# Dilated attention: score matmuls split into 32-row array tiles, with parity-masked operands replacing the per-head masks

A Trainium2 kernel in raw Bass, reviewed for correctness before it was run.

## The reference

~~~python
import numpy as np
import os as _os
import jax
import jax.numpy as jnp
def _softmax(x, axis=-1):
    return jax.nn.softmax(x, axis=axis)
def _gelu(x):
    return jax.nn.gelu(x, approximate=True)
def _silu(x):
    return jax.nn.silu(x)
def _sigmoid(x):
    return jax.nn.sigmoid(x)
def _layernorm(x, axis=-1, eps=1e-05):
    m = jnp.mean(x, axis=axis, keepdims=True)
    v = jnp.var(x, axis=axis, keepdims=True)
    return (x - m) / jnp.sqrt(v + eps)
def _scatter_add(tgt, idx, src, axis=0):
    return tgt.at[idx].add(src)
def _segment_sum(src, seg, n):
    return jax.ops.segment_sum(src, seg, n)
kernel_name = 'mk_seq_postln_d2_jaxref_r4_1f0b2b'
def setup_inputs(seed: int=0):
    np.random.seed(seed)
    _w = jnp.asarray
    def _L0_attn_setup():
        import jax, jax.numpy as jnp
        import numpy as np
        D_MODEL = 256
        NUM_HEADS = 16
        HEAD_DIM = D_MODEL // NUM_HEADS
        DILATION = 2
        SEGMENT = 256
        OFFSET = 0
        key = jax.random.key(seed)
        x = jax.random.normal(key, (4, 2048, D_MODEL), dtype=jnp.float32)
        return {'x': x}
    _L0_attn_in = _L0_attn_setup()
    def _L0_ffn_setup():
        import jax, jax.numpy as jnp
        import numpy as np
        B, S, DIM, FFN, E = (4, 512, 256, 1024, 8)
        key = jax.random.key(seed)
        k0, k1, k2, k3 = jax.random.split(key, 4)
        scale = 0.02
        return {'hidden_states': jax.random.normal(k0, (B, S, DIM), jnp.float32), 'router_w': jax.random.normal(k1, (DIM, E), jnp.float32) * scale, 'router_b': jnp.zeros((E,), jnp.float32), 'w1': jax.random.normal(k2, (E, DIM, 2 * FFN), jnp.float32) * scale, 'w2': jax.random.normal(k3, (E, FFN, DIM), jnp.float32) * scale}
    _L0_ffn_in = _L0_ffn_setup()
    def _L1_attn_setup():
        import jax, jax.numpy as jnp
        import numpy as np
        EPS = 1e-06
        key = jax.random.key(seed)
        kx, kw = jax.random.split(key)
        B, L, D = (4, 2048, 256)
        x = jax.random.normal(kx, (B, L, D), dtype=jnp.float32)
        W = jax.random.normal(kw, (D, 3 * D), dtype=jnp.float32) * 0.02
        return {'x': x, 'W': W}
    _L1_attn_in = _L1_attn_setup()
    def _L1_ffn_setup():
        import jax, jax.numpy as jnp
        import numpy as np
        B, M, D = (4, 512, 256)
        N, P = (64, 32)
        key = jax.random.key(seed)
        k1, k2, k3, k4 = jax.random.split(key, 4)
        x = jax.random.normal(k1, (B, M, D), dtype=jnp.float32)
        phi = jax.random.normal(k2, (D, N, P), dtype=jnp.float32) * (1.0 / np.sqrt(D))
        W = jax.random.normal(k3, (N, D, D), dtype=jnp.float32) * (1.0 / np.sqrt(D))
        b = jax.random.normal(k4, (N, D), dtype=jnp.float32) * 0.01
        return {'x': x, 'phi': phi, 'W': W, 'b': b}
    _L1_ffn_in = _L1_ffn_setup()
    _d = {'L0_attn_x': _L0_attn_in['x'], 'L0_ffn_router_w': _L0_ffn_in['router_w'], 'L0_ffn_router_b': _L0_ffn_in['router_b'], 'L0_ffn_w1': _L0_ffn_in['w1'], 'L0_ffn_w2': _L0_ffn_in['w2'], 'L1_attn_W': _L1_attn_in['W'], 'L1_ffn_phi': _L1_ffn_in['phi'], 'L1_ffn_W': _L1_ffn_in['W'], 'L1_ffn_b': _L1_ffn_in['b']}
    _x0 = _d['L0_attn_x']
    _d['L0_attn_x'] = jax.random.normal(jax.random.fold_in(jax.random.key(seed), 1), (4, 1024, 256), dtype=_x0.dtype)
    del _x0
    return _d
def reference(L0_attn_x, L0_ffn_router_w, L0_ffn_router_b, L0_ffn_w1, L0_ffn_w2, L1_attn_W, L1_ffn_phi, L1_ffn_W, L1_ffn_b):
    def _L0_attn_ref(x):
        import jax, jax.numpy as jnp
        import numpy as np
        D_MODEL = 256
        NUM_HEADS = 16
        HEAD_DIM = D_MODEL // NUM_HEADS
        DILATION = 2
        SEGMENT = 256
        OFFSET = 0
        b, n, d = x.shape
        n_seg = n // SEGMENT
        k = SEGMENT // DILATION
        local_idx = OFFSET + DILATION * jnp.arange(k)
        global_idx = SEGMENT * jnp.arange(n_seg)[:, None] + local_idx[None, :]
        xs = x[:, global_idx, :]
        qh = xs.reshape(b, n_seg, k, NUM_HEADS, HEAD_DIM)
        scale = 1.0 / jnp.sqrt(jnp.asarray(HEAD_DIM, dtype=xs.dtype))
        scores = jnp.einsum('bsqhd,bskhd->bshqk', qh, qh) * scale
        attn = jax.nn.softmax(scores, axis=-1)
        seg_out = jnp.einsum('bshqk,bskhd->bsqhd', attn, qh)
        a_os = seg_out.reshape(b, n_seg * k, d)
        idx = jnp.broadcast_to(global_idx.reshape(-1), (b, n_seg * k))
        a_denoms = a_os.sum(axis=-1)
        def mix(o_b, den_b, idx_b):
            sums = jnp.zeros((n,), o_b.dtype).at[idx_b].add(den_b)
            alphas = den_b / sums[idx_b]
            return jnp.zeros((n, d), o_b.dtype).at[idx_b].add(o_b * alphas[:, None])
        return jax.vmap(mix)(a_os, a_denoms, idx)
    def _L0_ffn_ref(hidden_states, router_w, router_b, w1, w2):
        import jax, jax.numpy as jnp
        import numpy as np
        B, S, DIM, FFN, E = (4, 512, 256, 1024, 8)
        b, s, d = hidden_states.shape
        x = hidden_states.reshape(-1, d)
        logits = x @ router_w + router_b
        route = jax.nn.softmax(logits, axis=1)
        max_prob = jnp.max(route, axis=1, keepdims=True)
        max_ind = jnp.argmax(route, axis=1)
        out = jnp.zeros_like(x)
        num_experts = w1.shape[0]
        for e in range(num_experts):
            h = x @ w1[e]
            a, g = jnp.split(h, 2, axis=1)
            y = jax.nn.silu(a) * g @ w2[e]
            out = jnp.where((max_ind == e)[:, None], y, out)
        out = out * max_prob
        return out.reshape(b, s, d)
    def _L1_attn_ref(x, W):
        import jax, jax.numpy as jnp
        import numpy as np
        EPS = 1e-06
        D = x.shape[-1]
        qkv = x @ W
        q, k, v = jnp.split(qkv, 3, axis=-1)
        q = jax.nn.elu(q) + 1.0
        k = jax.nn.elu(k) + 1.0
        KV = jnp.einsum('bld,blh->bhd', k, v)
        k_sum = k.sum(axis=1)
        Z = 1.0 / (jnp.einsum('bld,bd->bl', q, k_sum) + EPS)
        V = jnp.einsum('bld,bhd,bl->blh', q, KV, Z)
        return V
    def _L1_ffn_ref(x, phi, W, b):
        import jax, jax.numpy as jnp
        import numpy as np
        B, M, D = (4, 512, 256)
        N, P = (64, 32)
        logits = jnp.einsum('bmd,dnp->bmnp', x, phi)
        dispatch = jax.nn.softmax(logits, axis=0)
        bsz, m, n, p = logits.shape
        combine = jax.nn.softmax(logits.reshape(bsz, m, n * p), axis=-1).reshape(bsz, m, n, p)
        slots = jnp.einsum('bmd,bmnp->bnpd', x, dispatch)
        y = jnp.einsum('bnpd,nde->bnpe', slots, W) + b[None, :, None, :]
        out = jnp.einsum('bnpd,bmnp->bmd', y, combine)
        return out
    x = L0_attn_x
    x = _layernorm(x + _L0_attn_ref(x), axis=-1)
    x = _layernorm(x + _L0_ffn_ref(x, L0_ffn_router_w, L0_ffn_router_b, L0_ffn_w1, L0_ffn_w2), axis=-1)
    x = _layernorm(x + _L1_attn_ref(x, L1_attn_W), axis=-1)
    x = _layernorm(x + _L1_ffn_ref(x, L1_ffn_phi, L1_ffn_W, L1_ffn_b), axis=-1)
    return x
_drawn_inputs = setup_inputs
def setup_inputs(seed=0):
    import zlib
    import numpy as np
    out = dict(_drawn_inputs(seed))
    spreads = {'L0_ffn_router_b': (0.0, 0.8)}
    factors = {'L0_ffn_router_w': 8.0, 'L0_ffn_w1': 7.904, 'L0_ffn_w2': 8.0, 'L1_ffn_b': 64.0}
    for name, (base, spread) in spreads.items():
        noise = np.random.default_rng([zlib.crc32(name.encode()), seed]).standard_normal(out[name].shape)
        drawn = base * np.exp(spread * noise) if base else spread * noise
        out[name] = jnp.asarray(drawn.astype(out[name].dtype))
    for name, factor in factors.items():
        out[name] = (out[name] * factor).astype(out[name].dtype)
    return out
~~~

## The kernel before

This version passed the check below.

Parts that the change does not touch are left out, as marked.

~~~python
from contextlib import ExitStack
import concourse.bass as bass
from concourse import mybir
ALU = mybir.AluOpType
ACT = mybir.ActivationFunctionType
X = mybir.AxisListType.X
F32 = mybir.dt.float32
F32R = mybir.dt.float32r
BF16 = mybir.dt.bfloat16
I32 = mybir.dt.int32
P = 128
B, S, D = 4, 1024, 256
KD = D // P
SEG = 256
NSEG = B * S // SEG
NT = B * S // P
TB = NT // B
NH, HD = 16, 16
UH = 4
UPS = NH // UH
HG = P // HD // UH
PH = 2 * UH
NE, FF = 8, 1024
SLOTS = NT + NE - 1
LN_EPS = 1e-5
def wait(eng, sem, count):
    if not isinstance(count, int) or count > 0:
        eng.wait_ge(sem, count)
def stages(step, lag, period, fresh, draining):
    k = step - lag
# ... lines 31 to 33 left out
def norm_steps(v, link, stats, mean, rstd, var, tmp, magic):
    link(v.tensor_tensor(mean, stats[:, :, 1], stats[:, :, 4], ALU.add),
         v.tensor_tensor(var, stats[:, :, 1], stats[:, :, 4], ALU.subtract),
         v.tensor_tensor(tmp, stats[:, :, 2], stats[:, :, 5], ALU.add))
    link(v.tensor_scalar(mean, mean, 0.5, None, ALU.mult),
         v.scalar_tensor_tensor(var, var, 0.25, var, ALU.mult, ALU.mult),
         v.tensor_scalar(tmp, tmp, 1.0 / D, LN_EPS, ALU.mult, ALU.add))
    link(v.tensor_tensor(var, var, tmp, ALU.add))
    link(v.tensor_scalar(magic, var.bitcast(I32), 1, None, ALU.logical_shift_right))
    link(v.tensor_scalar(rstd.bitcast(I32), magic, -1.0, 1597463007.0, ALU.mult, ALU.add))
    for _ in range(3):
        link(v.tensor_tensor(tmp, rstd, rstd, ALU.mult))
        link(v.scalar_tensor_tensor(tmp, tmp, -0.5, var, ALU.mult, ALU.mult))
        link(v.scalar_tensor_tensor(rstd, tmp, 1.5, rstd, ALU.add, ALU.mult))
NORM_LINKS = 18
class Scope:
    def __init__(self, nc, ctx, tag):
        self.nc, self.ctx, self.tag = nc, ctx, tag
    def sb(self, name, shape, dt=F32):
        return self.ctx.enter_context(self.nc.sbuf_tensor(f"{self.tag}_{name}", shape, dt))
    def ps(self, name, shape, dt=F32):
        return self.ctx.enter_context(self.nc.psum_tensor(f"{self.tag}_{name}", shape, dt))
    def sem(self, name):
        return self.ctx.enter_context(self.nc.semaphore(f"{self.tag}_{name}"))
def constants(nc, ctx, held, c):
    c["ident"] = Scope(nc, ctx, "const").sb("ident", [P, P])
    m = Scope(nc, held, "const")
    c["headmask"] = m.sb("headmask", [P, HG * UH])
    c["pick_raw"] = m.sb("pick_raw", [2 * PH, PH // 2, P])
    c["pick"] = m.sb("pick", [2 * PH, PH // 2, P], F32R)
# ... lines 64 to 70 left out
    c["iota_p"] = m.sb("iota_p", [P, 1])
    c["filled"] = m.sem("filled")
CONSTANT_STEPS = 28
def fill_constants(nc, c, pool):
    filled = c["filled"]
    g = nc.gpsimd
    n = 0
    for key, value in (("ident", 0.0), ("headmask", 1.0), ("pick_raw", 0.0), ("parity", 0.0), ("ones", 1.0), ("tri", 1.0)):
        g.memset(c[key][:], value).then_inc(filled, 1)
        n += 1
    g.iota(c["iota_r"][:], [[1, P]], base=0, channel_multiplier=0, allow_small_or_imprecise_dtypes=True).then_inc(filled, 1)
    g.iota(c["iota_s"][:], [[1, SLOTS + 1]], base=0, channel_multiplier=0, allow_small_or_imprecise_dtypes=True).then_inc(filled, 1)
    g.iota(c["iota_t"][:], [[1, NT]], base=0, channel_multiplier=0, allow_small_or_imprecise_dtypes=True).then_inc(filled, 1)
    g.iota(c["iota_p"][:], [[1, 1]], base=0, channel_multiplier=1, allow_small_or_imprecise_dtypes=True).then_inc(filled, 1)
    g.iota(c["eidx"][:], [[1, NE]], base=-NE, channel_multiplier=0, allow_small_or_imprecise_dtypes=True).then_inc(filled, 1)
    n += 5
    pool.wait_ge(filled, n)
    g.affine_select(out=c["ident"][:], in_=c["ident"][:], compare_op=ALU.not_equal, fill=1.0,
                    base=0, pattern=[[-1, P]], channel_multiplier=1).then_inc(filled, 1)
    g.affine_select(out=c["tri"][:], in_=c["tri"][:], compare_op=ALU.is_gt, fill=0.0,
                    base=0, pattern=[[1, P]], channel_multiplier=-1).then_inc(filled, 1)
    g.affine_select(out=c["headmask"][:], in_=c["headmask"][:], compare_op=ALU.is_ge, fill=0.0,
                    base=0, pattern=[[-HD, HG * UH]], channel_multiplier=1).then_inc(filled, 1)
    n += 3
    for i in range(PH):
        picks = (("pick_raw", i // 2 * PH + i % 2, [[-2, PH // 2], [0, P]]),) if i < 4 else ()
        for key, base, pattern in picks + (("parity", 2 * i, [[-1, 2]]),):
            g.affine_select(out=c[key][:], in_=c[key][:], compare_op=ALU.not_equal, fill=1.0,
                            base=-base, pattern=pattern, channel_multiplier=1).then_inc(filled, 1)
            n += 1
        pool.wait_ge(filled, n)
    g.affine_select(out=c["headmask"][:], in_=c["headmask"][:], compare_op=ALU.is_ge, fill=0.0,
                    base=HD - 1, pattern=[[HD, HG * UH]], channel_multiplier=-1).then_inc(filled, 1)
    pool.wait_ge(filled, n + 1)
    g.tensor_copy(c["pick"][:], c["pick_raw"][:]).then_inc(filled, 1)
    pool.wait_ge(filled, n + 2)
    assert n + 2 == CONSTANT_STEPS
def dilated_attention(nc, c, x_dram, x1, stats, weights):
    NSTEP = NSEG * 2
    AW = 2 * HD
    ctx = ExitStack()
    m = Scope(nc, ctx, "att")
    with ctx:
        xe = [m.sb(f"xe{i}", [P, D]) for i in range(2)]
        xaug = [m.sb(f"xaug{i}", [P, NH, AW]) for i in range(2)]
        xT = [m.sb(f"xT{i}", [P, KD, P]) for i in range(2)]
        xm = [m.sb(f"xm{i}", [P, UH, P]) for i in range(UPS)]
        prob = [m.sb(f"prob{i}", [P, UH, P]) for i in range(UPS)]
        mx = [m.sb(f"mx{i}", [P, PH]) for i in range(2)]
        negmax = [m.sb(f"negmax{i}", [P, 2 * PH], F32R) for i in range(2)]
        shift = [m.sb(f"shift{i}", [2 * PH, 2, P], F32R) for i in range(2)]
        outT = [m.sb(f"outT{i}", [P, UPS, P]) for i in range(2)]
        rden = [m.sb(f"rden{i}", [P, NH]) for i in range(2)]
        heads = [m.sb(f"heads{i}", [P, D]) for i in range(2)]
        small = [m.sb(f"small{i}", [P, 4]) for i in range(2)]
        psS = [m.ps(f"psS{i}", [P, UH, P]) for i in range(UPS)]
        psT = m.ps("psT", [P, KD, P])
        psM = m.ps("psM", [2 * PH, P])
        psOT = m.ps("psOT", [P, UPS, P])
        psO = m.ps("psO", [P, UPS, P])
        loaded, aug_ready, xT_raw, xT_ready, xm_ready = (m.sem(s) for s in ("loaded", "aug_ready", "xT_raw", "xT_ready", "xm_ready"))
        scored, max_ready, hi_ready, negmax_ready, max_turned, shift_ready, shifted, prob_ready = (
            m.sem(s) for s in ("scored", "max_ready", "hi_ready", "negmax_ready", "max_turned", "shift_ready", "shifted", "prob_ready"))
        out_raw, outT_ready, out_turned, rden_ready, heads_ready, fin, ones_set = (
            m.sem(s) for s in ("out_raw", "outT_ready", "out_turned", "rden_ready", "heads_ready", "fin", "ones_set"))
        even_loaded = [m.sem(f"even_loaded{i}") for i in range(2)]
        block = ctx.enter_context(nc.Block())
        def pair(i, k, lag):
            if isinstance(i, int) and not 0 <= i * 4 + k - lag < NSTEP:
                return None
            return i * 4 + (k - lag), (k - lag) % 2
        def segment(i, k, lag):
            if (k - lag) % 2 or isinstance(i, int) and not 0 <= i * 4 + k - lag < NSTEP:
                return None
            return i * 2 + (k - lag) // 2, (k - lag) // 2 % 2
        def steps(eng, step, last):
            for i in range(2):
                for k in range(4):
                    step(i, k)
            with eng.Fori(2, NSTEP // 4 - 1) as i:
                for k in range(4):
                    step(i, k)
            for k in range(4 + last):
                step(NSTEP // 4 - 1 + k // 4, k % 4)
        @block.sync
        def _(sp):
            src = x_dram.rearrange("b (g p w) d -> p (b g) (w d)", p=P, w=2)
            dst = x1[:].rearrange("p (g w) d -> p g (w d)", w=2)
            def load(i, segs):
                wait(sp, loaded, i * 16)
                sp.dma_start(dst[:, bass.ds(segs[0], 2), :], src[:, bass.ds(segs[0], 2), :]).then_inc(loaded, 16)
                for q in range(2):
                    if not isinstance(i, int):
                        sp.wait_ge(xT_raw, i * 2 + (q - 1))
                    sp.dma_start(xe[q][:], src[:, bass.ds(segs[q], 1), 0:D].rearrange("p a d -> p (a d)")).then_inc(even_loaded[q], 16)
            load(0, (0, 1))
            weights.load(sp, 0)
            with sp.Fori(1, NSEG // 2) as i:
                load(i, (sp.snap(i * 2), sp.snap(i * 2 + 1)))
        @block.gpsimd
        def _(pool):
            def masks(i):
                for k in range(2 * UPS):
                    q, g = divmod(k, UPS)
                    half, part = divmod(g, HG)
                    if g == 0:
                        wait(pool, xT_ready, i * 2 + (q + 1))
                    wait(pool, scored, i * 8 + (k - UPS + 1))
                    nc.gpsimd.tensor_tensor(
                        xm[g][:], xT[q][:, half, :].unsqueeze(1).to_broadcast([P, UH, P]),
                        c["headmask"][:, part * UH:(part + 1) * UH].unsqueeze(2).to_broadcast([P, UH, P]),
                        ALU.mult).then_inc(xm_ready, 1)
            fill_constants(nc, c, pool)
            masks(0)
            with pool.Fori(1, NSEG // 2) as i:
                masks(i)
        @block.tensor
        def _(pe):
            def score(i, k, n):
                at = pair(i, k, 0)
                if at is None:
                    return
                p, half = at
                u, g, q = p * 2 + n, half * 2 + n, k // 2
                wait(pe, xm_ready, u + 1)
                wait(pe, prob_ready, u - (UPS - 1))
                nc.tensor.matmul(psS[g][:].rearrange("p a b -> p (a b)"), xT[q][:, half, :],
                                 xm[g][:].rearrange("p a b -> p (a b)"), start=True, stop=True).then_inc(scored, 1)
            def turn_max(i, k):
                at = pair(i, k, 1)
                if at is None:
                    return
                p, half = at
                wait(pe, negmax_ready, p + 1)
                wait(pe, shift_ready, p)
                nc.tensor.transpose(psM[:], negmax[half][:].bitcast(F32), c["ident"][:]).then_inc(max_turned, 1)
            def add_max(i, k):
                at = pair(i, k, 1)
                if at is None:
                    return
                p, half = at
                wait(pe, shift_ready, p + 1)
                for a in range(2):
                    g = half * 2 + a
                    for n in range(UH // 2):
                        last = nc.tensor.matmul(psS[g][:, 2 * n:2 * n + 2, :].rearrange("p a t -> p (a t)"), c["pick"][:, a * (UH // 2) + n, :],
                                                shift[half][:].rearrange("p a t -> p (a t)"), start=False, stop=True,
                                                skip_group_check=True)
                    last.then_inc(shifted, 1)
            def gather(i, k):
                at = pair(i, k, 2)
                if at is None:
                    return
                p, half = at
                seg, q = i * 2 + (k - 2) // 2, (k - 2) // 2 % 2
                wait(pe, prob_ready, p * 2 + 2)
                if half == 0:
                    wait(pe, aug_ready, seg + 1)
                    wait(pe, outT_ready, seg)
                for g in (half * 2, half * 2 + 1):
                    for j in range(UH):
                        last = nc.tensor.matmul(psOT[j * AW:(j + 1) * AW, g, :], xaug[q][:, g * UH + j, :], prob[g][:, j, :],
                                                start=True, stop=True)
                last.then_inc(out_raw, 1)
            def turn_out(i, k):
                at = segment(i, k, 4)
                if at is None:
                    return
                seg, q = at
                wait(pe, outT_ready, seg + 1)
                wait(pe, heads_ready, seg)
                for g in range(UPS):
                    last = nc.tensor.transpose(psO[:, g, :], outT[q][:, g, :], c["ident"][:])
                last.then_inc(out_turned, 1)
            def turn_x(seg, q, loads):
                wait(pe, even_loaded[q], loads * 16)
                wait(pe, xT_ready, seg)
                for half in range(KD):
                    last = nc.tensor.transpose(psT[:, half, :], xe[q][:, half * P:(half + 1) * P], c["ident"][:])
                last.then_inc(xT_raw, 1)
            def step(i, k):
                score(i, k, 0)
                turn_max(i, k)
                score(i, k, 1)
                gather(i, k)
                add_max(i, k)
                at = segment(i, k, -2)
                if at is not None:
                    turn_x(*at, i + 1 + (k + 2) // 4)
                turn_out(i, k)
            pe.wait_ge(c["filled"], CONSTANT_STEPS)
            turn_x(0, 0, 1)
            steps(pe, step, 5)
        @block.scalar
        def _(act):
            def high(i, k):
                at = pair(i, k, 0)
                if at is None:
                    return
                p, half = at
                wait(act, max_ready, p * 2 + 2)
                wait(act, max_turned, p - 1)
                nc.scalar.activation(negmax[half][:, 0:PH], mx[half][:], ACT.Copy, scale=-1.0).then_inc(hi_ready, 1)
            def exponent(i, k):
                at = pair(i, k, 1)
                if at is None:
                    return
                p, half = at
                for n in range(2):
                    g = half * 2 + n
                    wait(act, shifted, p * 2 + (n + 1))
                    wait(act, out_raw, p - 1)
                    nc.scalar.activation(prob[g][:], psS[g][:], ACT.Exp, scale=HD ** -0.5).then_inc(prob_ready, 1)
            def keep_out(i, k):
                at = segment(i, k, 3)
                if at is None:
                    return
                seg, q = at
                wait(act, out_raw, seg * 2 + 2)
                wait(act, out_turned, seg - 1)
                nc.scalar.activation(outT[q][:], psOT[:], ACT.Copy).then_inc(outT_ready, 1)
            def augment(seg, q, loads):
                act.wait_ge(loaded, loads * 16)
                wait(act, out_raw, seg * 2 - 2)
                nc.scalar.activation(xaug[q][:, :, 0:HD],
                                     x1[:, bass.ds(seg * 2, 1), :].rearrange("p a (h d) -> p (a h) d", d=HD),
                                     ACT.Copy).then_inc(aug_ready, 1)
            def keep_x(seg, q):
                wait(act, xT_raw, seg + 1)
                wait(act, scored, (seg - 1) * UPS)
                nc.scalar.activation(xT[q][:], psT[:], ACT.Copy).then_inc(xT_ready, 1)
            def step(i, k):
                high(i, k)
                exponent(i, k)
                at = segment(i, k, -2)
                if at is not None:
                    keep_x(*at)
                keep_out(i, k)
                at = segment(i, k, -1)
                if at is not None:
                    augment(*at, i + 1 + (k + 1) // 4)
            keep_x(0, 0)
            act.wait_ge(ones_set, 4)
            augment(0, 0, 1)
            steps(act, step, 4)
        @block.vector
        def _(dve):
            v = nc.vector
            dve.wait_ge(c["filled"], CONSTANT_STEPS)
            for q in range(2):
                v.memset(xaug[q][:, :, HD:HD + 1], 1.0).then_inc(ones_set, 1)
                v.memset(xaug[q][:, :, HD + 1:AW], 0.0).then_inc(ones_set, 1)
            def maximum(i, k, n):
                at = pair(i, k, 0)
                if at is None:
                    return
                p, half = at
                wait(dve, scored, p * 2 + (n + 1))
                wait(dve, hi_ready, p - 1)
                wait(dve, negmax_ready, p - 1)
                v.tensor_reduce(mx[half][:, n * UH:(n + 1) * UH], psS[half * 2 + n][:], X, ALU.max).then_inc(max_ready, 1)
            def spread(i, k):
                at = pair(i, k, 1)
                if at is None:
                    return
                p, half = at
                wait(dve, max_turned, p + 1)
                wait(dve, shifted, p * 2 - 2)
                v.tensor_tensor(shift[half][:], psM[:].unsqueeze(1).to_broadcast([2 * PH, 2, P]),
                                c["parity"][:].unsqueeze(2).to_broadcast([2 * PH, 2, P]), ALU.mult).then_inc(shift_ready, 1)
            def low(i, k):
                at = pair(i, k, 0)
                if at is None:
                    return
                p, half = at
                wait(dve, hi_ready, p + 1)
                v.scalar_tensor_tensor(negmax[half][:, PH:2 * PH], mx[half][:], -1.0, negmax[half][:, 0:PH].bitcast(F32),
                                       ALU.mult, ALU.subtract).then_inc(negmax_ready, 1)
            def divide(i, k):
                at = segment(i, k, 5)
                if at is None:
                    return
                seg, q = at
                o = psO[:].rearrange("p g (j d) -> p (g j) d", d=AW)
                wait(dve, out_turned, seg + 1)
                wait(dve, heads_ready, seg - 1)
                v.reciprocal(rden[q][:].unsqueeze(2), o[:, :, HD:HD + 1]).then_inc(rden_ready, 1)
                wait(dve, rden_ready, seg + 1)
                wait(dve, fin, seg * 4 - 4)
                v.tensor_tensor(heads[q][:].rearrange("p (h d) -> p h d", d=HD), o[:, :, 0:HD],
                                rden[q][:].unsqueeze(2).to_broadcast([P, NH, HD]), ALU.mult).then_inc(heads_ready, 1)
            def total(i, k):
                at = segment(i, k, 5)
# ... lines 364 to 367 left out
                wait(dve, heads_ready, seg + 1)
                v.tensor_reduce(den, heads[q][:], X, ALU.add).then_inc(fin, 1)
                row_stats(seg, 1)
                wait(dve, fin, seg * 4 + 1)
                v.reciprocal(rec, den).then_inc(fin, 1)
            def finish(i, k):
# ... lines 374 to 379 left out
                wait(dve, fin, seg * 4 + 2)
                v.tensor_tensor(alpha, den, rec, ALU.mult).then_inc(fin, 1)
                wait(dve, fin, seg * 4 + 3)
                wait(dve, aug_ready, seg + 1)
                v.scalar_tensor_tensor(row, heads[q][:], alpha, row, ALU.mult, ALU.add).then_inc(fin, 1)
            def row_stats(seg, w):
                v.bn_stats(stats[:, bass.ds(seg * 2 + w, 1), :].rearrange("p a d -> p (a d)"),
# ... lines 387 to 404 left out
NCOL = SLOTS + 1
def normalise_and_route(nc, c, x1, stats, router_w, router_b, x1_dram, route, weights):
    ctx = ExitStack()
    m = Scope(nc, ctx, "route")
    XB = 3
    GT = 4
    with ctx:
# ... lines 412 to 426 left out
        PADT = NT // 2
# ... lines 428 to 467 left out
        def _(pe):
            def turn(i):
                wait(pe, kept, i * 2 + 2)
                wait(pe, xT_ready, i - XB + 1)
                for a in range(2):
                    for k in range(KD):
                        last = nc.tensor.transpose(psX[i % XB][:, a, k, :], x1[:, 2 * i + a, k * P:(k + 1) * P], c["ident"][:])
                last.then_inc(turned, 1)
            def score(g):
                wait(pe, xT_ready, g * 2 + 2)
                wait(pe, scores_ready, g - 1)
                for k in range(KD):
                    last = nc.tensor.matmul(psL[g % 2][:], rw[:, k, :], xT[g % 2][:, k].rearrange("p a t -> p (a t)"),
                                            start=k == 0, stop=k == KD - 1)
                last.then_inc(scored, 1)
            def turn_back(g):
                wait(pe, scores_ready, g + 1)
# ... lines 485 to 497 left out
            nc.tensor.matmul(psA.rearrange("p t e -> p (t e)"), c["tri"][:], onehot[:].rearrange("p t e -> p (t e)"),
                             start=True, stop=True).then_inc(counted, 1)
            nc.tensor.matmul(psB.rearrange("p t e -> p (t e)"), c["ones"][:], onehot[:].rearrange("p t e -> p (t e)"),
                             start=True, stop=True).then_inc(counted, 1)
            pe.wait_ge(tables_ready, 3)
            for t in range(NT):
# ... lines 504 to 506 left out
        def _(act):
            weights.divide_high(act, 0)
            def out(g):
                act.wait_ge(scored, g + 1)
                wait(act, routed, g - 1)
                nc.scalar.activation(logit_t[g % 2][:], psL[g % 2][:], ACT.Copy).then_inc(scores_ready, 1)
            for i in range(NT // 2):
                g = i // 2
                act.wait_ge(turned, i + 1)
                wait(act, scored, g - 1)
                nc.scalar.activation(xT[g % 2][:, :, i % 2 * 2:i % 2 * 2 + 2, :].rearrange("p k a t -> p a k t"),
                                     psX[i % XB][:], ACT.Copy).then_inc(xT_ready, 1)
                if i % 2 == 1 and g > 0:
                    out(g - 1)
# ... lines 521 to 525 left out
        def _(dve):
# ... lines 527 to 534 left out
            for t in range(NT):
                v.tensor_scalar(x1[:, t, :], x1[:, t, :], mean[:, t:t + 1], rstd[:, t:t + 1], ALU.subtract, ALU.mult).then_inc(kept, 1)
            dve.wait_ge(w_loaded, 32)
            dve.wait_ge(routed, NT // GT)
# ... lines 539 to 585 left out
            v.tensor_tensor(rows1[:], prow[:].unsqueeze(2).to_broadcast([P, NT, P]),
                            c["iota_r"][:].unsqueeze(1).to_broadcast([P, NT, P]), ALU.is_equal).then_inc(tables_ready, 1)
            link(v.tensor_tensor(slots1[:], ptile[:].unsqueeze(2).to_broadcast([P, NT, NCOL]),
                                 c["iota_s"][:].unsqueeze(1).to_broadcast([P, NT, NCOL]), ALU.is_equal))
            v.tensor_scalar(ids[:, :, 0:NCOL], slots1[:], c["iota_p"][:], None, ALU.mult).then_inc(tables_ready, 1)
            v.tensor_tensor(ids[:, :, NCOL:], slots1[:], c["iota_t"][:].unsqueeze(2).to_broadcast([P, NT, NCOL]),
                            ALU.mult).then_inc(tables_ready, 1)
            link(v.tensor_tensor(past[:], c["iota_s"][:].unsqueeze(2).to_broadcast([P, NCOL, NE - 1]),
                                 ends[:, 0:NE - 1].unsqueeze(1).to_broadcast([P, NCOL, NE - 1]), ALU.is_ge))
# ... lines 595 to 605 left out
NB = 512
FK = FF // P
class Weights:
# ... lines 609 to 635 left out
    def divide(self, pool, e):
        g, n = self.nc.gpsimd, 4 * e
        for loaded, raw, hi, lo in self.parts():
            flat = raw[:].rearrange("p k f -> p (k f)")
            pool.wait_ge(loaded, 16 * (e + 1))
            g.tensor_tensor(hi[:, e % 2, :], flat, self.zero[:].to_broadcast([P, flat.shape[1]]), ALU.add).then_inc(self.split, 1)
            pool.wait_ge(self.split, n + 1)
            g.tensor_tensor(lo[:, e % 2, :], flat, hi[:, e % 2, :].bitcast(F32), ALU.subtract).then_inc(self.split, 1)
            n += 2
def experts(nc, c, w, route, x1_dram, ys_dram):
    ctx = ExitStack()
    m = Scope(nc, ctx, "moe")
    with ctx:
# ... lines 649 to 689 left out
        def _(pool):
# ... lines 691 to 695 left out
            for slot in range(SLOTS):
                gather(slot)
            nc.gpsimd.memset(w.zero[:], 0.0).then_inc(w.zeroed, 1)
            pool.wait_ge(w.zeroed, 1)
            for e in range(2, NE):
# ... lines 701 to 790 left out
        def _(dve):
            v = nc.vector
            def step(s, q):
# ... lines 794 to 799 left out
                if live(t):
                    dve.wait_ge(silu_ready, t + 1)
                    dve.wait_ge(g_ready, t + 1)
                    wait(dve, h_turned, t)
                    v.tensor_tensor(hs[:], psH[:, 2:4, :].rearrange("p a b -> p (a b)"), act_a[:], ALU.mult).then_inc(hs_ready, 1)
                t = s
                if live(t):
# ... lines 807 to 813 left out
EPS = 1e-6
N, PS = 64, 32
NP = N * PS
BLK = 256
NBLK = NP // BLK
NPB = BLK // PS
MC = TB
CH = NP // P
MB = 4
def linear_attention(nc, c, route, x1_dram, ys_dram, w_dram, phi_dram, x, ph, pl):
    LAG = 2
    KB = 4
    ctx = ExitStack()
    m = Scope(nc, ctx, "lin")
    with ctx:
# ... lines 829 to 865 left out
        NQ = KD * 2
        PC = 256
        PARTS = KD * NP // PC
        PARTS_PER_ROW = 1
# ... lines 870 to 874 left out
        def _(sp):
            rows = x1_dram.rearrange("(t p) d -> p t d", p=P)
            sp.dma_start(w_raw[:], w_dram.rearrange("(k p) f -> p k f", p=P)).then_inc(w_loaded, 16)
            for b in range(B):
                if b == 2:
                    sp.dma_start(phi[:], phi_dram.rearrange("(k p) n s -> p k (n s)", p=P)).then_inc(phi_loaded, 16)
                if b == 1:
                    sp.wait_ge(gathered[TB - 1], 16)
                sp.dma_start(x[:, b * TB:(b + 1) * TB, :], rows[:, b * TB:(b + 1) * TB, :]).then_inc(x_loaded[b], 16)
        @block.gpsimd
        def _(pool):
# ... lines 886 to 1034 left out
        def _(dve):
# ... lines 1036 to 1042 left out
            def root(which, ready):
                norm_steps(v, link, stats[which][:], mean[which][:], rstd[which][:], var[:], tmp[:], magic[:])
                v.scalar_tensor_tensor(drop[which][:], mean[which][:], -1.0, rstd[which][:], ALU.mult, ALU.mult).then_inc(ready, 1)
            def residual(s, j):
                t = s * TB + j
                dve.wait_ge(gathered[t if s == 0 else TB - 1 + s], 16 if s == 0 else 16 * TB)
                dve.wait_ge(x_loaded[s], 16)
                wait(dve, normed, s * TB)
                v.scalar_tensor_tensor(xb[:, j, :], yg[:, t, :], route["prob"][:, t:t + 1], x[:, t, :], ALU.mult, ALU.add).then_inc(summed, 1)
                if j > 0:
                    moments(t - 1, j - 1)
# ... lines 1054 to 1065 left out
            def query(s, i):
# ... lines 1067 to 1070 left out
                v.scalar_tensor_tensor(qT[:, chunk, half * NB:(half + 1) * NB], qe[g % 3][:], 1.0, qr[g % 3][:],
                                       ALU.min, ALU.add).then_inc(q_ready, 1)
            def keys(s, j):
                t = s * TB + j
                wait(dve, added, t - KB + 1)
                wait(dve, kv_read, 3 * t + 2)
                v.scalar_tensor_tensor(kk[t % KB][:], ke[t % KB][:], 1.0, kr[t % KB][:], ALU.min, ALU.add).then_inc(k_ready, 1)
            def invert(s, j):
                t = s * TB + j
# ... lines 1080 to 1082 left out
            def output(s, j):
                t = s * TB + j
                wait(dve, z_ready, t + 1)
                if j == 0:
                    wait(dve, finished, s * TB)
                v.scalar_tensor_tensor(xo[:, j, :], psO[t % 2][:, 0:D], z[t % 2][:, 1:2], x[:, t, :], ALU.mult, ALU.add).then_inc(o_ready, 1)
            def output_moments(s, j):
                wait(dve, o_ready, s * TB + j + 1)
# ... lines 1091 to 1124 left out
            for j in range(TB // 2, TB):
                v.tensor_scalar(x[:, (B - 1) * TB + j, :], xo[:, j, :], mean[1][:, j:j + 1], rstd[1][:, j:j + 1],
                                ALU.subtract, ALU.mult).then_inc(finished, 1)
def dispatch(nc, c, ph, pl, x, rowmax, w_dram, b_dram, l_dram, y_dram):
    LAG = 2
    ctx = ExitStack()
    m = Scope(nc, ctx, "disp")
    with ctx:
# ... lines 1133 to 1152 left out
        HALF = NPB // 2
        EVAC = LAG - 1
        y_step = {4: 0, 5: 1}
        l_bank = (0, 1, 0, 1, 0, 0, 0, 1)
        Y_BANK = 1
        PIECES, AT_ONCE = NT // 2, 4
        def pieces(step):
            return range(step * AT_ONCE, min((step + 1) * AT_ONCE, PIECES))
        def piece_bank(g):
            return psS[g % 4 // 2][:, g % 2 * 2:g % 2 * 2 + 2, :].rearrange("p a (k t) -> p a k t", k=KD)
        def piece(part, g):
            b = g % 2 * 2
            return part[:].rearrange("p k (b j t) -> p b k j t", b=B, j=TB)[:, b:b + 2, :, g // 2, :]
# ... lines 1166 to 1197 left out
        def _(pe):
            def turn(g):
# ... lines 1200 to 1204 left out
                last.then_inc(turned, 1)
            def score(k, mc):
                g = k * MC + mc
                if isinstance(k, int) and k == 0:
# ... lines 1209 to 1268 left out
        def _(act):
# ... lines 1270 to 1277 left out
            def step(k, mc, fresh=False, draining=False):
# ... lines 1279 to 1289 left out
                if mc == EVAC and not fresh:
                    wait(act, gone, k * MC)
                    for kd in range(KD):
                        nc.scalar.activation(slots[:, kd].rearrange("p n b s -> p b n s"),
                                             psS[kd][:].rearrange("p b (n s) -> p b n s", s=PS), ACT.Copy).then_inc(slots_ready, 1)
                if not draining:
                    wait(act, less, 2 * g + 2)
# ... lines 1297 to 1304 left out
        def _(pool):
            def step(k, mc):
                g = k * MC + mc
                wait(pool, exp_ready, g + 1)
                nc.gpsimd.tensor_tensor(s2[:], e[mc % 4][:, 0:2, :], e[mc % 4][:, 2:4, :], ALU.add).then_inc(pair_sum, 1)
                wait(pool, pair_sum, g + 1)
                nc.gpsimd.tensor_tensor(rs[mc % 2][:], s2[:, 0, :], s2[:, 1, :], ALU.add).then_inc(sum_ready, 1)
                wait(pool, rsum_ready, g + 1)
                nc.gpsimd.tensor_tensor(e[mc % 4][:], e[mc % 4][:], rs[mc % 2][:].unsqueeze(1).to_broadcast([P, B, BLK]),
                                        ALU.mult).then_inc(share_ready, 1)
            for mc in range(MC):
                step(0, mc)
# ... lines 1317 to 1320 left out
        def _(dve):
# ... lines 1322 to 1327 left out
            def copy_y(k, h):
# ... lines 1329 to 1331 left out
                v.tensor_tensor(yb[:], psL[Y_BANK][:], bt[:, h * HALF:(h + 1) * HALF, :],
                                ALU.add).then_inc(y_ready, 1)
            def invert(g, mc):
                wait(dve, sum_ready, g + 1)
# ... lines 1336 to 1368 left out
def combine(nc, c, x, rowmax, l_dram, y_dram, out_dram):
    LAG = 2
    QS = CH // 4
    STEPS = TB * QS
    LB = 4
    EB = 4
    ctx = ExitStack()
    m = Scope(nc, ctx, "comb")
    with ctx:
# ... lines 1378 to 1399 left out
        FIRST_SPLIT = 2 * QS
        HT = TB // 2
# ... lines 1402 to 1425 left out
        def _(pool):
# ... lines 1427 to 1429 left out
            for b in range(1, B):
                pool.wait_ge(y_loaded, b * 16 + 16)
                for ch in range(CH):
                    cols = slice(ch * D, (ch + 1) * D)
                    wait(pool, gone, (b - 1) * STEPS)
                    g_.tensor_tensor(yh[:, b % 2, cols], y_in[:, ch, :], zero[:].to_broadcast([P, D]), ALU.add).then_inc(y_split, 1)
                    pool.wait_ge(y_split, FIRST_SPLIT + ((b - 1) * CH + ch) * 2 + 1)
                    g_.tensor_tensor(yl[:, b % 2, cols], y_in[:, ch, :], yh[:, b % 2, cols].bitcast(F32), ALU.subtract).then_inc(y_split, 1)
        @block.tensor
        def _(pe):
            def turn(b, s):
# ... lines 1441 to 1447 left out
                last.then_inc(turned, 1)
            def contract(b, s, odd):
                j, q = divmod(s, QS)
                wait(pe, lo_ready, b * STEPS + (s + 1))
# ... lines 1452 to 1462 left out
                last.then_inc(gone, 1)
            def step(b, s, odd, odd_before, fresh=False, draining=False):
                if not draining:
                    turn(b, s)
# ... lines 1467 to 1508 left out
        def _(dve):
            v = nc.vector
            v.tensor_reduce(negtop[:], rowmax[:], X, ALU.max).then_inc(top_ready, 1)
            dve.wait_ge(top_ready, 1)
            v.tensor_scalar(negtop[:], negtop[:], -1.0, None, ALU.mult).then_inc(top_ready, 1)
            def row(t):
                return x[:, bass.ds(t, 1), :].rearrange("p a d -> p (a d)")
            def collect(b, j):
# ... lines 1517 to 1519 left out
                wait(dve, gone, b * STEPS + (j + 1) * QS)
                v.scalar_tensor_tensor(xo[:, j, :], psO[j % 2][:, 0:D], rden[:, j % 2:j % 2 + 1], row(t), ALU.mult, ALU.add).then_inc(summed, 1)
                wait(dve, summed, t + 1)
                v.bn_stats(stats[:, j, :], xo[:, j, :]).then_inc(stat, 1)
            def norm(b, h):
# ... lines 1525 to 1533 left out
                for a in range(HT):
                    v.tensor_scalar(row(t0 + a), xo[:, h * HT + a, :], mean[:, a:a + 1], rstd[:, a:a + 1], ALU.subtract, ALU.mult).then_inc(normed, 1)
            def step(b, s, fresh=False):
                wait(dve, hi_ready, b * STEPS + (s + 1))
# ... lines 1538 to 1556 left out
def program(nc, x_in, router_w, router_b, w1, w2, w_attn, phi, w_slot, b_slot, out):
    x1_dram = nc.dram_tensor("x1_rows", [NT * P, D], F32, kind="Internal").ap()
    ys_dram = nc.dram_tensor("sorted_y", [SLOTS * P, D], F32, kind="Internal").ap()
    l_dram = nc.dram_tensor("logits", [NT, P, NP], F32, kind="Internal").ap()
    y_dram = nc.dram_tensor("slot_y", [B, N, PS, D], F32, kind="Internal").ap()
# ... lines 1562 to 1582 left out
def kernel(L0_attn_x, L0_ffn_router_w, L0_ffn_router_b, L0_ffn_w1, L0_ffn_w2, L1_attn_W, L1_ffn_phi, L1_ffn_W, L1_ffn_b):
# ... lines 1584 to 1590 left out
    for name, value in given.items():
        a = np.ascontiguousarray(value)
        arrays[f"in_{name}"] = a
        args.append(nc.dram_tensor(f"in_{name}", a.shape, mybir.dt.from_np(a.dtype), kind="ExternalInput").ap())
    args.append(nc.dram_tensor("out", (B, S, D), F32, kind="ExternalOutput").ap())
# ... lines 1596 to 1598 left out
~~~

## The change

The change cuts the GpSimd masking work and the size of the score matmuls. Instead of four masked copies of `xT` per group, GpSimd makes one copy for even heads and one for odd heads, using a `[P, 2]` `oddness` mask derived on VectorE from `headmask`. Each head's score is then a K=32 matmul over the row strip that holds its pair of heads. The strips are issued in the order (0, 2), then (1, 3), so that neighbouring row tiles write different PSUM banks.

~~~diff
--- before.py
+++ after.py
@@ -113,9 +113,10 @@
     with ctx:
         xe = [m.sb(f"xe{i}", [P, D]) for i in range(2)]
         xaug = [m.sb(f"xaug{i}", [P, NH, AW]) for i in range(2)]
         xT = [m.sb(f"xT{i}", [P, KD, P]) for i in range(2)]
-        xm = [m.sb(f"xm{i}", [P, UH, P]) for i in range(UPS)]
+        xm = [m.sb(f"xm{i}", [P, KD, 2, P]) for i in range(2)]
+        oddness = m.sb("oddness", [P, 2])
         prob = [m.sb(f"prob{i}", [P, UH, P]) for i in range(UPS)]
         mx = [m.sb(f"mx{i}", [P, PH]) for i in range(2)]
         negmax = [m.sb(f"negmax{i}", [P, 2 * PH], F32R) for i in range(2)]
         shift = [m.sb(f"shift{i}", [2 * PH, 2, P], F32R) for i in range(2)]
@@ -132,8 +133,9 @@
         scored, max_ready, hi_ready, negmax_ready, max_turned, shift_ready, shifted, prob_ready = (
             m.sem(s) for s in ("scored", "max_ready", "hi_ready", "negmax_ready", "max_turned", "shift_ready", "shifted", "prob_ready"))
         out_raw, outT_ready, out_turned, rden_ready, heads_ready, fin, ones_set = (
             m.sem(s) for s in ("out_raw", "outT_ready", "out_turned", "rden_ready", "heads_ready", "fin", "ones_set"))
+        oddness_ready = m.sem("oddness_ready")
         even_loaded = [m.sem(f"even_loaded{i}") for i in range(2)]
         block = ctx.enter_context(nc.Block())
         def pair(i, k, lag):
             if isinstance(i, int) and not 0 <= i * 4 + k - lag < NSTEP:
@@ -169,34 +171,37 @@
                 load(i, (sp.snap(i * 2), sp.snap(i * 2 + 1)))
         @block.gpsimd
         def _(pool):
             def masks(i):
-                for k in range(2 * UPS):
-                    q, g = divmod(k, UPS)
-                    half, part = divmod(g, HG)
-                    if g == 0:
-                        wait(pool, xT_ready, i * 2 + (q + 1))
-                    wait(pool, scored, i * 8 + (k - UPS + 1))
-                    nc.gpsimd.tensor_tensor(
-                        xm[g][:], xT[q][:, half, :].unsqueeze(1).to_broadcast([P, UH, P]),
-                        c["headmask"][:, part * UH:(part + 1) * UH].unsqueeze(2).to_broadcast([P, UH, P]),
-                        ALU.mult).then_inc(xm_ready, 1)
+                for q in range(2):
+                    seg = i * 2 + q
+                    wait(pool, xT_ready, seg + 1)
+                    for half in range(KD):
+                        wait(pool, scored, seg * UPS - 2 * UPS + 2 * half + 2)
+                        nc.gpsimd.tensor_tensor(xm[q][:, half], xT[q][:, half, :].unsqueeze(1).to_broadcast([P, 2, P]),
+                                                oddness[:].unsqueeze(2).to_broadcast([P, 2, P]), ALU.mult).then_inc(xm_ready, 1)
             fill_constants(nc, c, pool)
+            pool.wait_ge(oddness_ready, 1)
             masks(0)
             with pool.Fori(1, NSEG // 2) as i:
                 masks(i)
         @block.tensor
         def _(pe):
-            def score(i, k, n):
+            def score(i, k, groups):
                 at = pair(i, k, 0)
                 if at is None:
                     return
                 p, half = at
-                u, g, q = p * 2 + n, half * 2 + n, k // 2
-                wait(pe, xm_ready, u + 1)
-                wait(pe, prob_ready, u - (UPS - 1))
-                nc.tensor.matmul(psS[g][:].rearrange("p a b -> p (a b)"), xT[q][:, half, :],
-                                 xm[g][:].rearrange("p a b -> p (a b)"), start=True, stop=True).then_inc(scored, 1)
+                q = k // 2
+                wait(pe, xm_ready, p + 1)
+                for r in groups:
+                    n, rows = r // 2, slice(r * 2 * HD, (r + 1) * 2 * HD)
+                    wait(pe, prob_ready, p * 2 + n - (UPS - 1))
+                    for odd in range(2):
+                        last = nc.tensor.matmul(psS[half * 2 + n][:, r % 2 * 2 + odd, :], xT[q][rows, half, :], xm[q][rows, half, odd, :],
+                                                start=True, stop=True)
+                    if r % 2 == 1:
+                        last.then_inc(scored, 1)
             def turn_max(i, k):
                 at = pair(i, k, 1)
                 if at is None:
                     return
@@ -248,11 +253,11 @@
                 for half in range(KD):
                     last = nc.tensor.transpose(psT[:, half, :], xe[q][:, half * P:(half + 1) * P], c["ident"][:])
                 last.then_inc(xT_raw, 1)
             def step(i, k):
-                score(i, k, 0)
+                score(i, k, (0, 2))
                 turn_max(i, k)
-                score(i, k, 1)
+                score(i, k, (1, 3))
                 gather(i, k)
                 add_max(i, k)
                 at = segment(i, k, -2)
                 if at is not None:
@@ -316,8 +321,9 @@
         @block.vector
         def _(dve):
             v = nc.vector
             dve.wait_ge(c["filled"], CONSTANT_STEPS)
+            v.tensor_reduce(oddness[:], c["headmask"][:].rearrange("p (r a) -> p a r", a=2), X, ALU.add).then_inc(oddness_ready, 1)
             for q in range(2):
                 v.memset(xaug[q][:, :, HD:HD + 1], 1.0).then_inc(ones_set, 1)
                 v.memset(xaug[q][:, :, HD + 1:AW], 0.0).then_inc(ones_set, 1)
             def maximum(i, k, n):
~~~

## The check

The check is the build for the chip, then a run in the instruction-level simulator with its race detector on. The run must end, and the outputs must be finite and agree with the reference within bounds. The ways it can end:

A. it passes
B. a data race: two accesses to the same memory (SBUF, PSUM or DRAM) that nothing orders, a PSUM bank conflict among them
C. a semaphore race: a wait that different increments can meet, or an increment or clear that is not ordered with a wait and can change what the wait sees
D. deadlock or hang: instructions wait on each other for ever, whether the build finds the cycle, the simulator stops, or the run times out
E. NaN or inf turns up in an output or on the way
F. wrong values: finite, but they differ from the reference by more than the check allows
G. a read of memory that was never written or still holds another tile's data, or an access out of bounds
H. the build refuses the kernel: no space, an operand or instruction that the hardware rules do not allow, or a check of the builder such as low-precision accumulation
I. the chip stops the program with an error

## The review, before the run

**Mask.** `headmask[p, h]` is 1 where `p // 16 == h`. Reducing `"p (r a) -> p a r"` over r gives `oddness[p, a]` = 1 where the head's parity is a. VectorE waits for `CONSTANT_STEPS` before it reads, and GpSimd waits `oddness_ready` 1 before `masks(0)`. Safe.

**Indices.** Strip r holds heads 2r and 2r+1 of the half. The output goes to `psS[half * 2 + n][:, r % 2 * 2 + odd, :]` with n = r // 2. That is head 4n + 2(r % 2) + odd = 2r + odd, which is right. The raw scores are therefore correct.

**xm_ready.** There is one increment per (segment, half), so pair p waits for p + 1. Every trip matches.

**Reuse of `xm[q]`.** Segment s, half h waits `scored` >= 4s - 8 + 2h + 2. That is exactly the end of segment s-2, half h. Safe.

**scored.** Only strips 1 and 3 increment, so there are still two per pair. TensorE completes in order, so strips 0 and 2 are covered. `maximum` and `keep_x` keep valid counts.

**Reuse of `psS`.** Pair p-2, group n has its exponent at count 2p + n - 3, which is what `p * 2 + n - (UPS - 1)` asks for. The four banks of `psS` are unchanged.

**Deadlock.** The first score call now also waits for the n = 1 exponent of pair p-2, ahead of `turn_max`. That exponent needs `add_max` of pair p-2, which TensorE issued at the end of step p-1, and ScalarE's earlier waits also refer to finished steps. There is no cycle.

**Space and build.** `xm` shrinks from 8 KiB to 4 KiB per partition. Operand starts 0/32/64/96 are legal row tiles, and the passing kernel already uses output start 96 in `gather`. A small doubt remains over start 96 on the inputs.

**PSUM written bits: the least trusted place.** `psS[g]` is `[P, 4, 128]` fp32, exactly one 2 KiB bank. Before, one 512-column matmul with `start=True` filled the bank and left every column's bit set. `add_max` then added the shift with `start=False`.

Now four 128-column matmuls fill that bank, each with `start=True, stop=True`. The Trainium skill, "PSUM — Partial Sum Buffer", says such a first matmul clears the bits of the whole bank on the quadrants it writes, though not the data. It then sets bits only on its own columns.

For bank n = 0 the trace is:
- Strip 0, odd 0: bits set on block 0.
- Strip 0, odd 1: bank cleared, bits set on block 1.
- Strip 1, odd 0: bank cleared, bits set on block 2.
- Strip 1, odd 1: bank cleared, bits set on block 3 only.

The data of all four blocks survives, so `maximum` reads true scores and the shift is right. Then `add_max` writes `psS[g][:, 2 * n:2 * n + 2, :]` with `start=False`. Blocks 0, 1 and 2 have clear bits, so they are overwritten with the shift alone. Block 3 accumulates correctly. Bank n = 1 behaves the same way with strips 2 and 3. `skip_group_check=True` on these matmuls switches off the group check that might have objected.

**Effect.** For 12 of 16 heads, `prob` becomes exp(-max/4), the same for every key. The ones column normalises it, so those heads return the plain mean of 128 rows, close to zero for normal inputs.

The true result has a self score near 16/4 = 4 and a self weight near 0.2, plus a tilt from the other keys, or roughly 0.4 of the row. Even rows enter the first layer norm well off, and expert choices can flip after it. Everything stays finite, since the exponentials are positive and the denominators nonzero. The race detector has nothing to report, because the accesses are ordered.

A cure would be `start=True` only on the first matmul into each bank, with `skip_group_check=True` on all four and `start=False` on the other three. Their clear bits would make them overwrite and set.

Chances: A 7%, B 3%, C 1%, D 2%, E 2%, F 78%, G 1%, H 5%, I 1%.

Forecast: F

## The result

The version failed with a data race.

~~~text
PsumBankConflict: PSUM bank conflict (core 0): PE WRITE(att_psS0) and the earlier PE WRITE(att_psS0) both use PSUM bank 0, partitions 0-31, and nothing orders them: the earlier instruction is PE instruction #4 and engine PE is only synchronized with PE instructions through #2. PSUM collision: two Tensor Engine matmuls from different row tiles (stationary operands at SBUF partitions 0 and 32, tiling mode 32x128) write the same PSUM bank quadrant (partitions 0-127 and 0-127) without ordering. The PE array runs different row tiles of one tiling mode concurrently; on trn2 this is NRT error 1004 (PSUM_COLLISION) at 4 or more fp32 columns per matmul and silently wrong sums at 1-2 columns. Order the two with a semaphore wait, or put them on different banks. (neuron-cc's scheduler fences such pairs, in a pass concourse does not run; Tile serializes the accesses to each PSUM bank.)
Prior Instruction I-209 :  PE Matmult out=[dt.float32@att_psS0_set+128:[[512, 128], [1, 128]]] in=[dt.float32@att_xm0_set+128:[[512, 32], [1, 128]], dt.float32@att_xT0_set:[[256, 32], [1, 128]]] start_tensor_calc=True stop_tensor_calc=True tile_size=(32, 128) tile_position=(0, 0) 
Current Instruction I-213 :  PE Matmult wait:S[att_xm_ready]>=1 out=[dt.float32@att_psS0_set+256:[[512, 128], [1, 128]]] in=[dt.float32@att_xm0_set+16384:[[512, 32], [1, 128]], dt.float32@att_xT0_set+8192:[[256, 32], [1, 128]]] start_tensor_calc=True stop_tensor_calc=True tile_size=(32, 128) tile_position=(32, 0) 
~~~

## The repair

A later version passed the same check. Against the failing version:

~~~diff
--- before.py
+++ after.py
@@ -169,44 +169,46 @@
             weights.load(sp, 0)
             with sp.Fori(1, NSEG // 2) as i:
                 load(i, (sp.snap(i * 2), sp.snap(i * 2 + 1)))
         @block.gpsimd
         def _(pool):
             def masks(i):
                 for q in range(2):
                     seg = i * 2 + q
                     wait(pool, xT_ready, seg + 1)
-                    for half in range(KD):
-                        wait(pool, scored, seg * UPS - 2 * UPS + 2 * half + 2)
-                        nc.gpsimd.tensor_tensor(xm[q][:, half], xT[q][:, half, :].unsqueeze(1).to_broadcast([P, 2, P]),
-                                                oddness[:].unsqueeze(2).to_broadcast([P, 2, P]), ALU.mult).then_inc(xm_ready, 1)
+                    wait(pool, scored, seg * UPS - UPS)
+                    nc.gpsimd.tensor_tensor(xm[q][:], xT[q][:].unsqueeze(2).to_broadcast([P, KD, 2, P]),
+                                            oddness[:].unsqueeze(1).unsqueeze(3).to_broadcast([P, KD, 2, P]), ALU.mult).then_inc(xm_ready, 1)
             fill_constants(nc, c, pool)
             pool.wait_ge(oddness_ready, 1)
             masks(0)
             with pool.Fori(1, NSEG // 2) as i:
                 masks(i)
         @block.tensor
         def _(pe):
-            def score(i, k, groups):
+            def score(i, k, half):
                 at = pair(i, k, 0)
                 if at is None:
                     return
-                p, half = at
+                p, top = at
                 q = k // 2
-                wait(pe, xm_ready, p + 1)
-                for r in groups:
-                    n, rows = r // 2, slice(r * 2 * HD, (r + 1) * 2 * HD)
-                    wait(pe, prob_ready, p * 2 + n - (UPS - 1))
-                    for odd in range(2):
-                        last = nc.tensor.matmul(psS[half * 2 + n][:, r % 2 * 2 + odd, :], xT[q][rows, half, :], xm[q][rows, half, odd, :],
-                                                start=True, stop=True)
-                    if r % 2 == 1:
-                        last.then_inc(scored, 1)
+                if half == 0:
+                    wait(pe, xm_ready, i * 2 + k // 2 + 1)
+                for odd in range(2):
+                    for n in range(2):
+                        r = top * 2 + n
+                        rows = slice(r * 2 * HD, (r + 1) * 2 * HD)
+                        if half == 0 and odd == 0:
+                            wait(pe, prob_ready, p * 2 + n - (UPS - 1))
+                        last = nc.tensor.matmul(psS[r][:, half * 2 + odd, :], xT[q][rows, half, :], xm[q][rows, half, odd, :],
+                                                start=half == 0 and odd == 0, stop=True, skip_group_check=True)
+                        if half == 1 and odd == 1:
+                            last.then_inc(scored, 1)
             def turn_max(i, k):
                 at = pair(i, k, 1)
                 if at is None:
                     return
                 p, half = at
                 wait(pe, negmax_ready, p + 1)
                 wait(pe, shift_ready, p)
                 nc.tensor.transpose(psM[:], negmax[half][:].bitcast(F32), c["ident"][:]).then_inc(max_turned, 1)
             def add_max(i, k):
@@ -226,43 +228,45 @@
                 at = pair(i, k, 2)
                 if at is None:
                     return
                 p, half = at
                 seg, q = i * 2 + (k - 2) // 2, (k - 2) // 2 % 2
                 wait(pe, prob_ready, p * 2 + 2)
                 if half == 0:
                     wait(pe, aug_ready, seg + 1)
                     wait(pe, outT_ready, seg)
-                for g in (half * 2, half * 2 + 1):
-                    for j in range(UH):
-                        last = nc.tensor.matmul(psOT[j * AW:(j + 1) * AW, g, :], xaug[q][:, g * UH + j, :], prob[g][:, j, :],
-                                                start=True, stop=True)
+                for a in range(KD):
+                    for r in (half * 2, half * 2 + 1):
+                        for odd in range(2):
+                            g, j = divmod(a * 2 * UH + r * 2 + odd, UH)
+                            last = nc.tensor.matmul(psOT[j * AW:(j + 1) * AW, g, :], xaug[q][:, g * UH + j, :], prob[r][:, a * 2 + odd, :],
+                                                    start=True, stop=True)
                 last.then_inc(out_raw, 1)
             def turn_out(i, k):
                 at = segment(i, k, 4)
                 if at is None:
                     return
                 seg, q = at
                 wait(pe, outT_ready, seg + 1)
                 wait(pe, heads_ready, seg)
                 for g in range(UPS):
                     last = nc.tensor.transpose(psO[:, g, :], outT[q][:, g, :], c["ident"][:])
                 last.then_inc(out_turned, 1)
             def turn_x(seg, q, loads):
                 wait(pe, even_loaded[q], loads * 16)
                 wait(pe, xT_ready, seg)
                 for half in range(KD):
                     last = nc.tensor.transpose(psT[:, half, :], xe[q][:, half * P:(half + 1) * P], c["ident"][:])
                 last.then_inc(xT_raw, 1)
             def step(i, k):
-                score(i, k, (0, 2))
+                score(i, k, 0)
                 turn_max(i, k)
-                score(i, k, (1, 3))
+                score(i, k, 1)
                 gather(i, k)
                 add_max(i, k)
                 at = segment(i, k, -2)
                 if at is not None:
                     turn_x(*at, i + 1 + (k + 2) // 4)
                 turn_out(i, k)
             pe.wait_ge(c["filled"], CONSTANT_STEPS)
             turn_x(0, 0, 1)
             steps(pe, step, 5)
~~~

## Which parts matter

Each of these was run through the same check:

- only the part of the repair at lines 178 to 181 (from `for half in range(KD):`) of the failing version: failed with a data race, as before
- only the part of the repair at lines 235 to 238 (from `for g in (half * 2, half * 2 + 1):`) of the failing version: failed with a data race, as before
- the repair without its part at lines 178 to 181 (from `for half in range(KD):`) of the failing version: failed with a data race ("RaceCondition: Single-core race (core 0) / READ(att_xm0) without proper synchronization with prior op WRITE(att_xm0) which is Pool instruction #35, but this READ is only synchronized with Pool instructions through #34. / Prior Instruction I-162 :  PL TensorTensor out=[dt.float32@att_xm0_set+256:[[512, 128], [1, 256]]] in=[dt.float32@att_xT0_set+128:[[256, 128], [0, 2], [1, 128]], dt.float32@att_oddness_set:[[2, 128], [1, 2], [0, 128]]] op=AluOpType.mult  update:S[att_xm_ready]++1")
- the repair without its part at lines 235 to 238 (from `for g in (half * 2, half * 2 + 1):`) of the failing version: gave wrong values ("output 0 (4, 1024, 256): relative error 3.884e-01 (under 2e-2 is asked for); farthest at (2, 736, 255): -2.9402806758880615 for 0.9401664733886719")

## Why

The fault is in `score`. The row strip of the array and n come from `n, rows = r // 2, slice(r * 2 * HD, (r + 1) * 2 * HD)`. The bank comes from `psS[half * 2 + n]`. So strips 0 and 1 (partitions 0 and 32) write one bank, and strips 2 and 3 (64 and 96) write the next. `step` issues `(0, 2)` and later `(1, 3)`. That puts other matmuls between the two row tiles of a bank, but no wait on the first tile's completion.

The message can be counted out. `turn_x(0, 0, 1)` issues two transposes, PE #1 and #2. In the first step, strip 0 issues #3 (odd 0) and #4 (odd 1). The latter is the earlier write in the message: `att_psS0` at +128, tile position (0, 0).

`turn_max` returns at once there, since no pair precedes the first. Strip 1, odd 0 then writes `att_psS0` at +256 from tile position (32, 0). It carries only the wait `S[att_xm_ready]>=1`. GpSimd meets that wait after `xT_ready`, which follows `xT_raw`, which follows #2. Hence PE is "only synchronized with PE instructions through #2", and #4 is unordered. Each matmul has 128 columns, and both write partitions 0-127.

The Trainium skill, "PSUM — Partial Sum Buffer", says that different row tiles may not access one bank at the same time and that software must prevent it.

The cure is the rewritten `score`, with its two calls in `step`. It writes `psS[r]` with `r = top * 2 + n`, so each bank takes score matmuls from one row strip. The half of `xT` now selects the block, `half * 2 + odd`. This removes the sharing of a bank by two score strips and does not merely quiet the check. The run without the `gather` part supports this: it ended with wrong values and reported no race.

The other two parts follow from the new layout and cannot cure anything alone. Each by itself failed as before.
- **Masks.** A pair now reads both halves of `xm`. One GpSimd instruction fills them, with one `xm_ready` per segment, and reuse waits for the whole of segment s-2. Without this part, `i * 2 + k // 2 + 1` is met in the first segment after half 0 alone, and the read of `att_xm0` races with the write at +256.
- **Gather.** Bank r, block 2a + odd now holds head 8a + 2r + odd, where the old `gather` reads it as head 4r + 2a + odd. They agree only when 2r = 6a, which is heads 0, 1, 14 and 15. The other twelve are mixed up, and that run gave relative error 3.884e-01.

The rewrite also changes `start=True` on every matmul to `start=half == 0 and odd == 0`. By the same skill page, a matmul that opens a group clears the written bits of the whole bank on its quadrants. In the failing version the last of four would leave bits only on its own block, and `add_max` with `start=False` would then overwrite the other three. That would be a second, separate fault, giving wrong values. No run isolates it: the failing version stopped at the conflict, and no run separates the start flags from the bank mapping (not run). Nor was a semaphore wait between the strips tried (not run). It would order the writes but leave the written bits as they were.

## On a chip

The hazard is one of the chip, not only of the checker. The Trainium skill, "PSUM — Partial Sum Buffer", measured error 1004 on trn2 for two row tiles of one tiling mode writing one bank and quadrant at 4 or more fp32 columns, and these matmuls write 128. No chip run is shown, and whether strips 0 and 1 really overlap in time, with strip 2's two matmuls between them, is not settled.

## The review in hindsight

The review put B at 3% and forecast F. The step that went wrong is "The race detector has nothing to report, because the accesses are ordered." It took TensorE's writes among themselves as ordered by program order. "TensorE completes in order, so strips 0 and 2 are covered" is sound for the `scored` increments, but it does not keep two row tiles from writing one bank at the same time.

The needed facts were already in the text. It called 0/32/64/96 "legal row tiles", and its trace put strip 0 and strip 1 into "bank n = 0". Setting `rows` beside `psS[half * 2 + n]` shows two strips per bank. The only waits in `score`, `xm_ready` and `prob_ready`, count other engines' work and say nothing of strip 0 of the same pair. "The four banks of `psS` are unchanged" was true of the allocation, but the number of row tiles writing each bank had changed.

The written-bits analysis follows the skill page, and the repair's start flags match the cure it proposed. No run reached that fault. The cure alone would have left both strips in one bank, and so the conflict (not run).

## What to carry to other kernels

When a matmul is cut into row tiles by slicing its operands' partitions, list for each PSUM bank the row strips that write it. If two or more of one tiling mode write the same quadrant of a bank, the later needs a wait on the earlier one's completion or an explicit drain, or they need separate banks; matmuls issued in between are not an order the checker accepts. When the cure moves data to other banks, follow the new layout into every producer count and every consumer index, since leaving either old here gave a new race or wrong values. Look also at which matmul of each bank carries `start=True`, because by the Trainium skill it clears the written bits of the whole bank on the quadrants it writes.
